# Token embedding, tanh recurrence, gating and a top-1 mixture-of-experts layer

A Trainium2 kernel in raw Bass, and a series of changes to it. Each change is traced through the code, then its result is given.

Each of the five engines runs its own program, and named semaphores alone order them. The kernel gathers and normalises embedding rows, then runs a tanh recurrence on 16 lanes of 32 positions in parallel, each lane warmed up by 48 earlier steps. The vector engine tests whether neighbouring lanes meet within `TOL`; if `agree_i` is 0, the tensor and scalar engines recompute the states chunk by chunk through `piece`. Gating, a second normalisation and routing follow, and rows are scattered by expert into 23 blocks of 128. `pipelined` then runs the expert blocks on four engines as an unrolled prologue, a two-step `Fori` and a tail, with buffers alternating by `u`.

## The inputs

The reference program's inputs, by name, type and shape:

~~~text
x: int32 [4, 512]
L0_tok_W: float32 [128, 50257]
L0_attn_A: float32 [128, 128]
L0_attn_B: float32 [128, 128]
L0_attn_C: float32 [128, 128]
L0_attn_Wg: float32 [128, 128]
L0_attn_bg: float32 [128]
L0_attn_Wo: float32 [128, 128]
L0_attn_bo: float32 [128]
L0_ffn_gate_w: float32 [8, 128]
L0_ffn_w1: float32 [8, 512, 128]
L0_ffn_w2: float32 [8, 128, 512]
L0_ffn_w3: float32 [8, 512, 128]
L0_ffn_sw1: float32 [512, 128]
L0_ffn_sw2: float32 [128, 512]
~~~

## The kernel

This version passes the check below.

~~~python
from contextlib import ExitStack
import numpy as np
import concourse.bass as bass
from concourse import mybir
P = 128
BATCH, SEQ = 4, 512
EXPERTS, INNER = 8, 512
CHUNK = 32
CHUNKS = SEQ // CHUNK
WARM = 48
COLS = CHUNKS * BATCH
PADC = 2 * BATCH
XW = COLS + PADC
STEPS = WARM + CHUNK
MAIN = (1 + WARM) * COLS
TILES = BATCH * SEQ // P
GROUPS = TILES // 4
GC = 4 * P
IC = INNER // P
BLOCKS = TILES + EXPERTS - 1
ROW = P + 2
NO_ROW = 4096
EPS = 1e-5
TOL = 2.0 ** -18
F32 = mybir.dt.float32
I32 = mybir.dt.int32
ALU = mybir.AluOpType
ACT = mybir.ActivationFunctionType
AX = mybir.AxisListType
C_IDENT, C_RANK, C_ONES, C_REV, C_CARRY, C_BLOCK, C_EPS, C_POW = 0, 128, 256, 384, 512, 640, 824, 840
C_END = 856
def shape_constants():
    c = np.zeros((P, C_END), np.float32)
    j = np.arange(P)
    c[:, C_IDENT:C_IDENT + P] = np.eye(P)
    c[:, C_RANK:C_RANK + P] = -(j[:, None] >= j[None, :]).astype(np.float32)
    c[:, C_ONES:C_ONES + P] = 1.0
    c[:, C_REV:C_REV + P] = np.tile(EXPERTS - np.arange(EXPERTS), TILES)
    c[:, C_CARRY:C_CARRY + P] = np.tile(np.arange(TILES) > 0, EXPERTS)
    c[:, C_BLOCK:C_BLOCK + BLOCKS * EXPERTS] = np.repeat(np.arange(BLOCKS), EXPERTS)
    c[:, C_EPS:C_EPS + TILES] = EPS
    c[:, C_POW:C_POW + TILES] = -0.5
    return c
def row_ids():
    q, t = np.arange(P)[:, None], np.arange(TILES)[None, :]
    pos = (q // BATCH % CHUNKS) * CHUNK + 2 * t + q // COLS
    return np.stack([(q % BATCH) * SEQ + pos, t * P + q], -1).astype(np.int32)
def build(nc, tok, ids, consts, emb, sq, bg, bo, gate, w1, w3, w2, sw1, sw2, out, dispatch, resid):
    with ExitStack() as ctx:
        def sb(name, shape, dt=F32):
            return ctx.enter_context(nc.sbuf_tensor(name, shape, dt))
        def sem(name):
            return ctx.enter_context(nc.semaphore(name))
        bank = [ctx.enter_context(nc.psum_tensor(f"bank{i}", [P, 512], F32)) for i in range(8)]
        tok_sb = sb("tok_sb", [P, TILES], I32)
        cst = sb("cst", [P, C_END])
        sq_sb = sb("sq_sb", [P, 5, P])
        bg_sb = sb("bg_sb", [P, 1])
        half_bg = sb("half_bg", [P, 1])
        bo_sb = sb("bo_sb", [P, P])
        gate_sb = sb("gate_sb", [P, EXPERTS])
        w1_sb = sb("w1_sb", [P, EXPERTS * INNER])
        w3_sb = sb("w3_sb", [P, EXPERTS * INNER])
        w2_sb = sb("w2_sb", [P, EXPERTS * INNER])
        sw1_sb = sb("sw1_sb", [P, INNER])
        sw2_sb = sb("sw2_sb", [P, IC, P])
        ident = cst[:, C_IDENT:C_IDENT + P]
        ones = cst[:, C_ONES:C_ONES + P]
        at, bt, ct, wgt, wot = (sq_sb[:, i, :] for i in range(5))
        emb_rows = sb("emb_rows", [P, TILES, P])
        stats = sb("stats", [P, TILES, 6])
        meanvar = sb("meanvar", [P, TILES, 2])
        vareps = sb("vareps", [P, TILES])
        rstd = sb("rstd", [P, TILES])
        norm_rows = sb("norm_rows", [P, TILES, P])
        x_in = sb("x_in", [P, CHUNK * XW])
        states = sb("states", [P, (1 + STEPS) * COLS])
        piece = sb("piece", [P, CHUNK, BATCH])
        diff = sb("diff", [P, COLS - BATCH])
        diff2 = sb("diff2", [P, COLS - BATCH])
        close = sb("close", [P, COLS - BATCH])
        close_row = sb("close_row", [P, 1])
        agree = sb("agree", [1, 1])
        agree_i = sb("agree_i", [1, 1], I32)
        resid_bo = sb("resid_bo", [P, TILES, P])
        hid = sb("hid", [P, 2, GC])
        gate_t = sb("gate_t", [P, 2, GC])
        gated = sb("gated", [P, 2, GC])
        attn_out = sb("attn_out", [P, TILES, P])
        stats2 = sb("stats2", [P, TILES, 6])
        meanvar2 = sb("meanvar2", [P, TILES, 2])
        vareps2 = sb("vareps2", [P, TILES])
        rstd2 = sb("rstd2", [P, TILES])
        rows = sb("rows", [P, TILES, ROW])
        x_ffn = sb("x_ffn", [P, TILES * P])
        ET = EXPERTS * TILES
        top = sb("top", [P, TILES])
        is_top = sb("is_top", [P, ET])
        rev_top = sb("rev_top", [P, ET])
        first_rev = sb("first_rev", [P, TILES])
        onehot = sb("onehot", [P, ET])
        upto = sb("upto", [P, ET])
        place = sb("place", [P, ET])
        place_all = sb("place_all", [P, ET])
        place_own = sb("place_own", [P, ET])
        blocks_i0 = sb("blocks_i0", [P, EXPERTS], I32)
        blocks_i = sb("blocks_i", [P, EXPERTS], I32)
        blocks_end = sb("blocks_end", [P, EXPERTS])
        blocks_start = sb("blocks_start", [P, EXPERTS])
        slot_f = sb("slot_f", [P, TILES])
        slot_i = sb("slot_i", [P, TILES], I32)
        past = sb("past", [1, BLOCKS * EXPERTS])
        block_expert_f = sb("block_expert_f", [1, BLOCKS])
        block_expert = sb("block_expert", [1, BLOCKS], I32)
        fill = sb("fill", [P, ROW])
        ids_all = sb("ids_all", [P, BLOCKS, 2])
        act_sh = sb("act_sh", [P, 2, IC, GC])
        base = sb("base", [P, TILES, P])
        xblk = sb("xblk", [P, 2, P])
        xblk_t = sb("xblk_t", [P, 2, P])
        silu = sb("silu", [P, 2, INNER])
        prod = sb("prod", [P, 2, INNER])
        prod_t = sb("prod_t", [P, 2, INNER])
        idb = [sb(f"idb{i}", [P, 2], I32) for i in range(2)]
        res_blk = [sb(f"res_blk{i}", [P, P]) for i in range(2)]
        out_blk = [sb(f"out_blk{i}", [P, P]) for i in range(2)]
        tok_in, small_in, weights_in = sem("tok_in"), sem("small_in"), sem("weights_in")
        sh_weights_in = sem("sh_weights_in")
        ids_in, filled, fill_stored = sem("ids_in"), sem("filled"), sem("fill_stored")
        gathered = [sem(f"gathered{g}") for g in range(GROUPS)]
        dve_step, pool_step = sem("dve_step"), sem("pool_step")
        var_ready, rstd_ready, norm_ready = sem("var_ready"), sem("rstd_ready"), sem("norm_ready")
        norm_turned, x_ready, pads_zero = sem("norm_turned"), sem("x_ready"), sem("pads_zero")
        pre_ready, state_ready = sem("pre_ready"), sem("state_ready")
        close_ready, close_turned, agree_ready = sem("close_ready"), sem("close_turned"), sem("agree_ready")
        seq_pre, seq_state, seq_kept = sem("seq_pre"), sem("seq_state"), sem("seq_kept")
        bg_ready, resid_ready = sem("bg_ready"), sem("resid_ready")
        c_done, hid_ready, wg_done, tanh_ready, gated_ready, wo_done, attn_ready = (
            sem(n) for n in ("c_done", "hid_ready", "wg_done", "tanh_ready", "gated_ready", "wo_done", "attn_ready"))
        var2_ready, rstd2_ready, rows_ready, rows_turned, xffn_ready, logits_done = (
            sem(n) for n in ("var2_ready", "rstd2_ready", "rows_ready", "rows_turned", "xffn_ready", "logits_done"))
        onehot_ready, counts_done, slots_ready, experts_ready = (
            sem(n) for n in ("onehot_ready", "counts_done", "slots_ready", "experts_ready"))
        dispatched = sem("dispatched")
        up_done, gelu_done, down_done, base_ready, base_stored = (
            sem(n) for n in ("up_done", "gelu_done", "down_done", "base_ready", "base_stored"))
        all_ids_in = sem("all_ids_in")
        xblk_in = [sem(f"xblk_in{i}") for i in range(2)]
        res_in = [sem(f"res_in{i}") for i in range(2)]
        out_stored = [sem(f"out_stored{i}") for i in range(2)]
        id_copied, blk_turned, xt_ready, h_done, silu_ready, prod_ready, prod_turned, prodt_ready, y_done, outb_ready = (
            sem(n) for n in ("id_copied", "blk_turned", "xt_ready", "h_done", "silu_ready", "prod_ready",
                             "prod_turned", "prodt_ready", "y_done", "outb_ready"))
        res_zero, first_id_copied = sem("res_zero"), sem("first_id_copied")
        block = ctx.enter_context(nc.Block())
        def pipelined(eng, body, lag):
            lo = lag if lag % 2 == 0 else lag + 1
            hi = lo + (BLOCKS - lo) // 2 * 2
            for k in range(lo):
                body(k, k % 2, k)
            with eng.Fori(0, (hi - lo) // 2) as m:
                for u in range(2):
                    body(m * 2 + (lo + u), u, None)
            for k in range(hi, BLOCKS + lag):
                body(k, k % 2, k)
        def pair_count(k, u, unit):
            return (k - u) * (unit // 2) + unit
        @block.sync
        def _(sp):
            sp.dma_start(tok_sb[:], tok).then_inc(tok_in, 16)
            sp.dma_start(cst[:], consts).then_inc(small_in, 16)
            sp.dma_start(sq_sb[:], sq).then_inc(small_in, 16)
            sp.dma_start(bg_sb[:], bg).then_inc(small_in, 16)
            sp.dma_start(bo_sb[:], bo.to_broadcast([P, P])).then_inc(small_in, 16)
            sp.dma_start(gate_sb[:], gate).then_inc(small_in, 16)
            sp.dma_start(rows[:].bitcast(I32)[:, :, P:ROW], ids).then_inc(ids_in, 16)
            sp.wait_ge(filled, 2)
            sp.dma_start(dispatch.rearrange("(k p) c -> p k c", p=P),
                         fill[:].unsqueeze(1).to_broadcast([P, BLOCKS, ROW])).then_inc(fill_stored, 16)
            sp.dma_start(sw1_sb[:], sw1).then_inc(sh_weights_in, 16)
            sp.dma_start(sw2_sb[:], sw2).then_inc(sh_weights_in, 16)
            sp.dma_start(w1_sb[:], w1).then_inc(weights_in, 16)
            sp.dma_start(w3_sb[:], w3).then_inc(weights_in, 16)
            sp.dma_start(w2_sb[:], w2).then_inc(weights_in, 16)
            sp.wait_ge(dispatched, 16 * TILES)
            sp.dma_start(ids_all[:], dispatch.rearrange("(k p) c -> p k c", p=P)[:, :, P:ROW]).then_inc(all_ids_in, 16)
            def load_block(k, u, static):
                if static is None or static >= 2:
                    sp.wait_ge(blk_turned, k - 1)
                sp.dma_start(xblk[:, u, :], dispatch[bass.ds(k * P, P), 0:P]).then_inc(xblk_in[u], 16)
            for k in range(2):
                load_block(k, k, k)
            for g in range(GROUPS):
                sp.wait_ge(base_ready, g + 1)
                sp.dma_start(resid.rearrange("(t p) d -> p t d", p=P)[:, 4 * g:4 * g + 4, :],
                             base[:, 4 * g:4 * g + 4, :]).then_inc(base_stored, 16)
            with sp.Fori(0, (BLOCKS - 3) // 2) as m:
                for u in range(2):
                    load_block(m * 2 + (2 + u), u, None)
            load_block(BLOCKS - 1, (BLOCKS - 1) % 2, BLOCKS - 1)
            for u in range(2):
                sp.wait_ge(out_stored[u], 16 * len(range(u, BLOCKS, 2)))
        @block.gpsimd
        def _(pool):
            pool.wait_ge(tok_in, 16)
            for t in range(TILES):
                pool.indirect_dma_start(out=emb_rows[:, t, :], out_offset=None, in_=emb,
                                        in_offset=bass.IndirectOffsetOnAxis(ap=tok_sb[:, t:t + 1], axis=0),
                                        ).then_inc(gathered[t // 4], 16)
            pool.memset(fill[:, 0:P], 0.0).then_inc(filled, 1)
            pool.memset(fill[:].bitcast(I32)[:, P:ROW], NO_ROW).then_inc(filled, 1)
            pool.wait_ge(small_in, 80)
            for g in range(GROUPS):
                ts = slice(4 * g, 4 * g + 4)
                pool.wait_ge(var_ready, g + 1)
                pool.tensor_tensor(rstd[:, ts], vareps[:, ts], cst[:, C_POW:C_POW + 4], ALU.pow).then_inc(rstd_ready, 1)
            for g in range(GROUPS):
                ts = slice(4 * g, 4 * g + 4)
                pool.tensor_tensor(resid_bo[:, ts, :], emb_rows[:, ts, :],
                                   bo_sb[:].unsqueeze(1).to_broadcast([P, 4, P]), ALU.add).then_inc(resid_ready, 1)
            for i in range(2):
                pool.memset(res_blk[i][:], 0.0).then_inc(res_zero, 1)
            for g in range(GROUPS):
                ts = slice(4 * g, 4 * g + 4)
                pool.wait_ge(var2_ready, g + 1)
                pool.tensor_tensor(rstd2[:, ts], vareps2[:, ts], cst[:, C_POW:C_POW + 4], ALU.pow).then_inc(rstd2_ready, 1)
            pool.wait_ge(fill_stored, 16)
            pool.wait_ge(ids_in, 16)
            pool.wait_ge(rows_ready, TILES)
            pool.wait_ge(slots_ready, 1)
            for t in range(TILES):
                pool.indirect_dma_start(out=dispatch, out_offset=bass.IndirectOffsetOnAxis(ap=slot_i[:, t:t + 1], axis=0),
                                        in_=rows[:, t, :], in_offset=None).then_inc(dispatched, 16)
            pool.wait_ge(all_ids_in, 16)
            pool.wait_ge(res_zero, 2)
            last_row = pool.to_reg(TILES * P - 1)
            def step(k, u, static):
                if static is None or static < BLOCKS:
                    if static is None or static >= 2:
                        pool.wait_ge(out_stored[u], pair_count(k - 2, u, 16))
                    pool.tensor_copy(idb[u][:], ids_all[:].bitcast(I32).rearrange("p k c -> p (k c)")[:, bass.ds(k * 2, 2)]
                                     ).then_inc(first_id_copied if static == 0 else id_copied, 1)
                    pool.wait_ge(base_stored, 16 * GROUPS)
                    if static == 0:
                        pool.wait_ge(first_id_copied, 1)
                    else:
                        pool.wait_ge(id_copied, k)
                    pool.indirect_dma_start(out=res_blk[u][:], out_offset=None, in_=resid,
                                            in_offset=bass.IndirectOffsetOnAxis(ap=idb[u][:, 1:2], axis=0),
                                            bounds_check=last_row, oob_is_err=False).then_inc(res_in[u], 16)
                if static is None or static >= 1:
                    pool.wait_ge(all_ids_in, 16)
                    pool.wait_ge(outb_ready, k)
                    pool.indirect_dma_start(out=out, out_offset=bass.IndirectOffsetOnAxis(ap=idb[1 - u][:, 0:1], axis=0),
                                            in_=out_blk[1 - u][:], in_offset=None,
                                            bounds_check=last_row, oob_is_err=False).then_inc(out_stored[1 - u], 16)
            pipelined(pool, step, 1)
        @block.tensor
        def _(pe):
            pe.wait_ge(small_in, 80)
            for g in range(GROUPS):
                if g >= 2:
                    pe.wait_ge(x_ready, g - 1)
                for i in range(4):
                    t = 4 * g + i
                    pe.wait_ge(norm_ready, t + 1)
                    mm = pe.transpose(bank[g % 2][:, i * P:(i + 1) * P], norm_rows[:, t, :], ident)
                mm.then_inc(norm_turned, 1)
            pe.wait_ge(x_ready, GROUPS)
            pe.wait_ge(pads_zero, 1)
            for i in range(STEPS):
                shift = -((i - WARM) // CHUNK)
                p = (i - WARM) % CHUNK
                x_at = p * XW + PADC - shift * BATCH
                pre = bank[i % 2][:, 0:COLS]
                pe.matmul(pre, bt, x_in[:, x_at:x_at + COLS], start=True, stop=False)
                pe.wait_ge(state_ready, i + 1)
                pe.matmul(pre, at, states[:, i * COLS:(i + 1) * COLS], start=False, stop=True).then_inc(pre_ready, 1)
            pe.wait_ge(close_ready, 1)
            pe.transpose(bank[2][0:1, 0:P], close_row[:, 0:1], ident).then_inc(close_turned, 1)
            pe.wait_ge(agree_ready, 1)
            ok = pe.value_load(agree_i[0:1, 0:1], min_val=0, max_val=1)
            with pe.If(ok == 0):
                with pe.Fori(0, CHUNKS) as c:
                    for p in range(CHUNK):
                        pre = bank[p % 2][:, 0:BATCH]
                        pe.matmul(pre, bt, x_in[:, bass.ds(c * BATCH + (p * XW + PADC), BATCH)], start=True, stop=False)
                        pe.wait_ge(seq_state, c * CHUNK + (p + 1))
                        pe.matmul(pre, at, piece[:, (p - 1) % CHUNK, :], start=False, stop=True).then_inc(seq_pre, 1)
                pe.wait_ge(seq_kept, CHUNKS)
            pe.wait_ge(state_ready, 1 + STEPS)
            for s in range(GROUPS + 4):
                if s < GROUPS:
                    g = s
                    if g >= 2:
                        pe.wait_ge(hid_ready, g - 1)
                    pe.matmul(bank[g % 2][:], ct, states[:, MAIN + g * GC:MAIN + (g + 1) * GC], start=True, stop=True
                              ).then_inc(c_done, 1)
                if 0 <= s - 1 < GROUPS:
                    g = s - 1
                    pe.wait_ge(hid_ready, g + 1)
                    if g >= 2:
                        pe.wait_ge(tanh_ready, g - 1)
                    pe.matmul(bank[2 + g % 2][:], wgt, hid[:, g % 2, :], start=True, stop=True).then_inc(wg_done, 1)
                if 0 <= s - 2 < GROUPS:
                    g = s - 2
                    pe.wait_ge(gated_ready, g + 1)
                    if g >= 2:
                        pe.wait_ge(attn_ready, g - 1)
                    for i in range(4):
                        mm = pe.matmul(bank[4 + g % 2][:, i * P:(i + 1) * P], gated[:, g % 2, i * P:(i + 1) * P], wot,
                                       start=True, stop=True)
                    mm.then_inc(wo_done, 1)
                if 0 <= s - 4 < GROUPS:
                    g = s - 4
                    if g >= 1:
                        pe.wait_ge(xffn_ready, g)
                    for i in range(4):
                        pe.wait_ge(rows_ready, 4 * g + i + 1)
                        mm = pe.transpose(bank[6][:, i * P:(i + 1) * P], rows[:, 4 * g + i, 0:P], ident)
                    mm.then_inc(rows_turned, 1)
                    pe.wait_ge(xffn_ready, g + 1)
                    for i in range(4):
                        t = 4 * g + i
                        mm = pe.matmul(bank[7][:, t * EXPERTS:(t + 1) * EXPERTS], x_ffn[:, t * P:(t + 1) * P], gate_sb[:],
                                       start=True, stop=True)
                    if g == GROUPS - 1:
                        mm.then_inc(logits_done, 1)
            def up(g):
                for i in range(IC):
                    n = g * IC + i
                    if n >= 2:
                        pe.wait_ge(gelu_done, n - 1)
                    pe.matmul(bank[n % 2][:], sw1_sb[:, i * P:(i + 1) * P], x_ffn[:, g * GC:(g + 1) * GC],
                              start=True, stop=True).then_inc(up_done, 1)
            def down(g):
                pe.wait_ge(gelu_done, (g + 1) * IC)
                if g >= 2:
                    pe.wait_ge(base_ready, g - 1)
                for t in range(4):
                    for i in range(IC):
                        mm = pe.matmul(bank[2 + g % 2][:, t * P:(t + 1) * P], act_sh[:, g % 2, i, t * P:(t + 1) * P],
                                       sw2_sb[:, i, :], start=(i == 0), stop=(i == IC - 1))
                mm.then_inc(down_done, 1)
            pe.wait_ge(sh_weights_in, 32)
            up(0)
            pe.wait_ge(onehot_ready, 1)
            pe.matmul(bank[4][:, 0:P], ones, onehot[:], start=True, stop=True)
            pe.matmul(bank[5][:, 0:P], cst[:, C_RANK:C_RANK + P], onehot[:], start=True, stop=True).then_inc(counts_done, 1)
            up(1)
            down(0)
            up(2)
            down(1)
            up(3)
            down(2)
            down(3)
            pe.wait_ge(weights_in, 48)
            pe.wait_ge(experts_ready, 1)
            pe.wait_ge(base_ready, GROUPS)
            def turn_block(k, u):
                pe.wait_ge(xblk_in[u], pair_count(k, u, 16))
                pe.transpose(bank[5][:, 0:P], xblk[:, u, :], ident).then_inc(blk_turned, 1)
            def step(k, u, static):
                live = lambda d: static is None or 0 <= static - d < BLOCKS
                if live(0):
                    e = pe.value_load(block_expert[0:1, bass.ds(k, 1)], min_val=0, max_val=EXPERTS - 1)
                    pe.wait_ge(xt_ready, k + 1)
                    if static is None or static >= 2:
                        pe.wait_ge(prod_ready, k - 1)
                    pe.matmul(bank[u][:], xblk_t[:, u, :], w1_sb[:, bass.ds(e * INNER, INNER)], start=True, stop=True
                              ).then_inc(h_done, 1)
                    pe.matmul(bank[2 + u][:], xblk_t[:, u, :], w3_sb[:, bass.ds(e * INNER, INNER)], start=True, stop=True
                              ).then_inc(h_done, 1)
                if live(-1):
                    turn_block(k + 1, 1 - u)
                if live(1):
                    pe.wait_ge(prod_ready, k)
                    if static is None or static >= 2:
                        pe.wait_ge(prodt_ready, k - 1)
                    for i in range(IC):
                        mm = pe.transpose(bank[4][:, i * P:(i + 1) * P], prod[:, 1 - u, i * P:(i + 1) * P], ident)
                    mm.then_inc(prod_turned, 1)
                if live(2):
                    e2 = pe.value_load(block_expert[0:1, bass.ds(k - 2, 1)], min_val=0, max_val=EXPERTS - 1)
                    pe.wait_ge(prodt_ready, k - 1)
                    if static is None or static >= 3:
                        pe.wait_ge(outb_ready, k - 2)
                    for i in range(IC):
                        mm = pe.matmul(bank[6][:, 0:P], prod_t[:, u, i * P:(i + 1) * P],
                                       w2_sb[:, bass.ds(e2 * INNER + i * P, P)], start=(i == 0), stop=(i == IC - 1))
                    mm.then_inc(y_done, 1)
            turn_block(0, 0)
            pipelined(pe, step, 2)
        @block.scalar
        def _(act):
            for g in range(GROUPS):
                act.wait_ge(norm_turned, g + 1)
                dst = x_in[:, 8 * g * XW:(8 * g + 8) * XW].rearrange("h (p k) -> h p k", k=XW)[:, :, PADC:XW]
                act.activation(dst, bank[g % 2][:].rearrange("h (p k) -> h p k", k=COLS), ACT.Copy).then_inc(x_ready, 1)
            for i in range(STEPS):
                act.wait_ge(pre_ready, i + 1)
                act.activation(states[:, (i + 1) * COLS:(i + 2) * COLS], bank[i % 2][:, 0:COLS], ACT.Tanh
                               ).then_inc(state_ready, 1)
            act.wait_ge(agree_ready, 1)
            ok = act.value_load(agree_i[0:1, 0:1], min_val=0, max_val=1)
            with act.If(ok == 0):
                with act.Fori(0, CHUNKS) as c:
                    for p in range(CHUNK):
                        act.wait_ge(seq_pre, c * CHUNK + (p + 1))
                        act.activation(piece[:, p, :], bank[p % 2][:, 0:BATCH], ACT.Tanh).then_inc(seq_state, 1)
                    act.wait_ge(seq_state, c * CHUNK + (CHUNK + 1))
                    act.activation(states[:, MAIN:].rearrange("h (p k) -> h p k", k=COLS)[:, :, bass.ds(c * BATCH, BATCH)],
                                   piece[:], ACT.Copy).then_inc(seq_kept, 1)
            act.wait_ge(bg_ready, 1)
            for s in range(GROUPS + 2):
                if s < GROUPS:
                    g = s
                    act.wait_ge(wg_done, g + 1)
                    if g >= 2:
                        act.wait_ge(gated_ready, g - 1)
                    act.activation(gate_t[:, g % 2, :], bank[2 + g % 2][:], ACT.Tanh, bias=half_bg[:, 0:1], scale=0.5
                                   ).then_inc(tanh_ready, 1)
                if s >= 2:
                    g = s - 2
                    act.wait_ge(rows_turned, g + 1)
                    act.activation(x_ffn[:, g * GC:(g + 1) * GC], bank[6][:], ACT.Copy).then_inc(xffn_ready, 1)
            for n in range(GROUPS * IC):
                g, i = divmod(n, IC)
                act.wait_ge(up_done, n + 1)
                if g >= 2:
                    act.wait_ge(down_done, g - 1)
                act.activation(act_sh[:, g % 2, i, :], bank[n % 2][:], ACT.Gelu).then_inc(gelu_done, 1)
            def step(k, u, static):
                if static is None or static < BLOCKS:
                    act.wait_ge(h_done, k * 2 + 1)
                    if static is None or static >= 2:
                        act.wait_ge(prod_ready, k - 1)
                    act.activation(silu[:, u, :], bank[u][:], ACT.Silu).then_inc(silu_ready, 1)
                if static is None or static >= 1:
                    act.wait_ge(prod_turned, k)
                    if static is None or static >= 3:
                        act.wait_ge(y_done, k - 2)
                    act.activation(prod_t[:, 1 - u, :], bank[4][:], ACT.Copy).then_inc(prodt_ready, 1)
            pipelined(act, step, 1)
        @block.vector
        def _(dve):
            n_step = [0]
            def then_wait(ins):
                n_step[0] += 1
                ins.then_inc(dve_step, 1)
                dve.wait_ge(dve_step, n_step[0])
            dve.memset(states[:, 0:COLS], 0.0)
            dve.memset(piece[:, CHUNK - 1, :], 0.0).then_inc(seq_state, 1)
            dve.memset(x_in[:].rearrange("h (p k) -> h p k", k=XW)[:, :, 0:PADC], 0.0).then_inc(pads_zero, 1)
            dve.memset(diff[:], 0.0).then_inc(state_ready, 1)
            dve.wait_ge(small_in, 80)
            dve.tensor_scalar(half_bg[:], bg_sb[:], 0.5, None, ALU.mult).then_inc(bg_ready, 1)
            def statistics(src, st, mv, ve, g, ready):
                for t in range(4 * g, 4 * g + 4):
                    ins = dve.bn_stats(st[:, t, :], src[:, t, :])
                then_wait(ins)
                for t in range(4 * g, 4 * g + 4):
                    ins = dve.bn_aggr(mv[:, t, :], st[:, t, :])
                then_wait(ins)
                ts = slice(4 * g, 4 * g + 4)
                dve.tensor_scalar(ve[:, ts], mv[:, ts, 1], EPS, None, ALU.add).then_inc(ready, 1)
            def normalise(dst, src, mv, rs, g, rs_ready, ready):
                dve.wait_ge(rs_ready, g + 1)
                for t in range(4 * g, 4 * g + 4):
                    dve.tensor_scalar(dst[:, t, 0:P], src[:, t, :], mv[:, t, 0:1], rs[:, t:t + 1],
                                      ALU.subtract, ALU.mult).then_inc(ready, 1)
            for g in range(GROUPS):
                dve.wait_ge(gathered[g], 64)
                statistics(emb_rows, stats, meanvar, vareps, g, var_ready)
            for g in range(GROUPS):
                normalise(norm_rows, emb_rows, meanvar, rstd, g, rstd_ready, norm_ready)
            dve.wait_ge(state_ready, 1 + STEPS)
            then_wait(dve.tensor_tensor(diff[:], states[:, MAIN - COLS + BATCH:MAIN],
                                        states[:, STEPS * COLS:(1 + STEPS) * COLS - BATCH], ALU.subtract))
            then_wait(dve.tensor_tensor(diff2[:], diff[:], diff[:], ALU.mult))
            then_wait(dve.tensor_scalar(close[:], diff2[:], TOL * TOL, None, ALU.is_le))
            dve.tensor_reduce(close_row[:], close[:], AX.X, ALU.min).then_inc(close_ready, 1)
            dve.wait_ge(close_turned, 1)
            then_wait(dve.tensor_reduce(agree[:], bank[2][0:1, 0:P], AX.X, ALU.min))
            dve.tensor_copy(agree_i[:], agree[:]).then_inc(agree_ready, 1)
            for s in range(GROUPS + 3):
                if s < GROUPS:
                    g = s
                    dve.wait_ge(c_done, g + 1)
                    if g >= 2:
                        dve.wait_ge(wg_done, g - 1)
                        dve.wait_ge(gated_ready, g - 1)
                    dve.tensor_copy(hid[:, g % 2, :], bank[g % 2][:]).then_inc(hid_ready, 1)
                if 0 <= s - 1 < GROUPS:
                    g = s - 1
                    dve.wait_ge(tanh_ready, g + 1)
                    dve.wait_ge(hid_ready, g + 1)
                    if g >= 2:
                        dve.wait_ge(wo_done, g - 1)
                    dve.scalar_tensor_tensor(out=gated[:, g % 2, :], in0=gate_t[:, g % 2, :], scalar=1.0,
                                             in1=hid[:, g % 2, :], op0=ALU.add, op1=ALU.mult).then_inc(gated_ready, 1)
                if 0 <= s - 2 < GROUPS:
                    g = s - 2
                    ts = slice(4 * g, 4 * g + 4)
                    dve.wait_ge(wo_done, g + 1)
                    dve.wait_ge(resid_ready, g + 1)
                    dve.scalar_tensor_tensor(out=attn_out[:, ts, :], in0=bank[4 + g % 2][:].rearrange("q (t d) -> q t d", t=4),
                                             scalar=0.5, in1=resid_bo[:, ts, :], op0=ALU.mult, op1=ALU.add
                                             ).then_inc(attn_ready, 1)
                    dve.wait_ge(attn_ready, g + 1)
                    statistics(attn_out, stats2, meanvar2, vareps2, g, var2_ready)
                if 0 <= s - 3 < GROUPS:
                    normalise(rows, attn_out, meanvar2, rstd2, s - 3, rstd2_ready, rows_ready)
            te = lambda ap: ap.rearrange("q (t e) -> q t e", e=EXPERTS)
            et = lambda ap: ap.rearrange("q (e t) -> q t e", e=EXPERTS)
            over = lambda ap: ap.unsqueeze(2).to_broadcast([P, TILES, EXPERTS])
            logits = bank[7][:, 0:ET]
            rev = cst[:, C_REV:C_REV + ET]
            dve.wait_ge(logits_done, 1)
            then_wait(dve.tensor_reduce(top[:], te(logits), AX.X, ALU.max))
            then_wait(dve.tensor_tensor(te(is_top[:]), te(logits), over(top[:]), ALU.is_ge))
            then_wait(dve.tensor_tensor(rev_top[:], is_top[:], rev, ALU.mult))
            then_wait(dve.tensor_reduce(first_rev[:], te(rev_top[:]), AX.X, ALU.max))
            dve.tensor_tensor(et(onehot[:]), te(rev), over(first_rev[:]), ALU.is_equal).then_inc(onehot_ready, 1)
            dve.wait_ge(counts_done, 1)
            dve.wait_ge(onehot_ready, 1)
            then_wait(dve.tensor_tensor_scan(upto[:], cst[:, C_CARRY:C_CARRY + ET], bank[4][:, 0:ET], 0.0,
                                             ALU.mult, ALU.add))
            then_wait(dve.tensor_tensor(place[:], bank[5][:, 0:ET], upto[:], ALU.add))
            counts = upto[:].rearrange("q (e t) -> q e t", e=EXPERTS)[:, :, TILES - 1]
            then_wait(dve.tensor_scalar(blocks_i0[:], counts, float(P - 1), None, ALU.add))
            then_wait(dve.tensor_scalar(blocks_i[:], blocks_i0[:], 7, None, ALU.logical_shift_right))
            then_wait(dve.tensor_tensor_scan(blocks_end[:], cst[:, C_ONES:C_ONES + EXPERTS], blocks_i[:], 0.0,
                                             ALU.mult, ALU.add))
            then_wait(dve.tensor_tensor(blocks_start[:], blocks_end[:], blocks_i[:], ALU.subtract))
            e_t = lambda ap: ap.rearrange("q (e t) -> q e t", e=EXPERTS)
            then_wait(dve.scalar_tensor_tensor(out=e_t(place_all[:]),
                                               in0=blocks_start[:].unsqueeze(2).to_broadcast([P, EXPERTS, TILES]),
                                               scalar=float(P), in1=e_t(place[:]), op0=ALU.mult, op1=ALU.add))
            then_wait(dve.tensor_tensor(place_own[:], place_all[:], onehot[:], ALU.mult))
            then_wait(dve.tensor_reduce(slot_f[:], et(place_own[:]), AX.X, ALU.add))
            dve.tensor_copy(slot_i[:], slot_f[:]).then_inc(slots_ready, 1)
            k_e = lambda ap: ap.rearrange("q (k e) -> q k e", e=EXPERTS)
            then_wait(dve.tensor_tensor(k_e(past[:]), k_e(cst[0:1, C_BLOCK:C_BLOCK + BLOCKS * EXPERTS]),
                                        blocks_end[0:1, :].unsqueeze(1).to_broadcast([1, BLOCKS, EXPERTS]), ALU.is_ge))
            then_wait(dve.tensor_reduce(block_expert_f[:], k_e(past[:]), AX.X, ALU.add))
            dve.tensor_scalar(block_expert[:], block_expert_f[:], float(EXPERTS - 1), None, ALU.min
                              ).then_inc(experts_ready, 1)
            for g in range(GROUPS):
                ts = slice(4 * g, 4 * g + 4)
                dve.wait_ge(down_done, g + 1)
                dve.tensor_tensor(base[:, ts, :], bank[2 + g % 2][:].rearrange("q (t d) -> q t d", t=4),
                                  attn_out[:, ts, :], ALU.add).then_inc(base_ready, 1)
            def take_turned(k, u):
                dve.wait_ge(blk_turned, k + 1)
                dve.tensor_copy(xblk_t[:, u, :], bank[5][:, 0:P]).then_inc(xt_ready, 1)
            def step(k, u, static):
                live = lambda d: static is None or 0 <= static - d < BLOCKS
                if live(-1):
                    take_turned(k + 1, 1 - u)
                if live(0):
                    dve.wait_ge(silu_ready, k + 1)
                    dve.wait_ge(h_done, k * 2 + 2)
                    if static is None or static >= 2:
                        dve.wait_ge(prod_turned, k - 1)
                    dve.tensor_tensor(prod[:, u, :], bank[2 + u][:], silu[:, u, :], ALU.mult).then_inc(prod_ready, 1)
                if live(2):
                    dve.wait_ge(y_done, k - 1)
                    dve.wait_ge(res_in[u], pair_count(k - 2, u, 16))
                    if static is None or static >= 4:
                        dve.wait_ge(out_stored[u], pair_count(k - 4, u, 16))
                    dve.tensor_tensor(out_blk[u][:], bank[6][:, 0:P], res_blk[u][:], ALU.add).then_inc(outb_ready, 1)
            take_turned(0, 0)
            pipelined(dve, step, 2)
_ARGS = ("tok", "ids", "consts", "emb", "sq", "bg", "bo", "gate", "w1", "w3", "w2", "sw1", "sw2")
def kernel(x, L0_tok_W, L0_attn_A, L0_attn_B, L0_attn_C, L0_attn_Wg, L0_attn_bg, L0_attn_Wo, L0_attn_bo,
           L0_ffn_gate_w, L0_ffn_w1, L0_ffn_w2, L0_ffn_w3, L0_ffn_sw1, L0_ffn_sw2):
    import concourse.bacc as bacc
    from concourse.bass_utils import run_bass_kernel_spmd
    row = np.ascontiguousarray
    tok = np.asarray(x).reshape(BATCH, CHUNKS, TILES, 2).transpose(3, 1, 0, 2).reshape(P, TILES)
    arrays = {
        "tok": row(tok),
        "ids": row_ids(),
        "consts": shape_constants(),
        "emb": row(np.asarray(L0_tok_W).T),
        "sq": row(np.stack([np.asarray(w).T for w in (L0_attn_A, L0_attn_B, L0_attn_C, L0_attn_Wg, L0_attn_Wo)], 1)),
        "bg": row(np.asarray(L0_attn_bg).reshape(P, 1)),
        "bo": row(np.asarray(L0_attn_bo).reshape(1, P)),
        "gate": row(np.asarray(L0_ffn_gate_w).T),
        "w1": row(np.asarray(L0_ffn_w1).transpose(2, 0, 1).reshape(P, EXPERTS * INNER)),
        "w3": row(np.asarray(L0_ffn_w3).transpose(2, 0, 1).reshape(P, EXPERTS * INNER)),
        "w2": row(np.asarray(L0_ffn_w2).reshape(EXPERTS, P, IC, P).transpose(3, 0, 2, 1).reshape(P, EXPERTS * INNER)),
        "sw1": row(np.asarray(L0_ffn_sw1).T),
        "sw2": row(np.asarray(L0_ffn_sw2).reshape(P, IC, P).transpose(2, 1, 0)),
    }
    nc = bacc.Bacc("TRN2", target_bir_lowering=False, num_devices=1)
    aps = [nc.dram_tensor(n, arrays[n].shape, mybir.dt.from_np(arrays[n].dtype), kind="ExternalInput").ap()
           for n in _ARGS]
    out = nc.dram_tensor("out", (BATCH * SEQ, P), F32, kind="ExternalOutput").ap()
    dispatch = nc.dram_tensor("dispatch", (BLOCKS * P, ROW), F32).ap()
    resid = nc.dram_tensor("resid", (TILES * P, P), F32).ap()
    build(nc, *aps, out, dispatch, resid)
    got = run_bass_kernel_spmd(nc, [arrays], core_ids=[0])
    return got.results[0]["out"].reshape(BATCH, SEQ, P)
~~~

## The check

Each version is built for the chip and then run in the instruction-level simulator with its race detector on. The run must end, and the outputs must be finite and agree with the reference within bounds. A version can fail by a data race (a PSUM bank conflict among them), a semaphore race, a deadlock, NaN or inf, wrong values, a read of memory that it has not written, or a refusal by the build. The simulator fills memory that was never written with NaN and refuses most reads of bytes that still belong to an earlier tile.

## Change 1, to the kernel above

~~~diff
--- before.py
+++ after.py
@@ -239,12 +239,10 @@
                     if static is None or static >= 2:
                         pool.wait_ge(out_stored[u], pair_count(k - 2, u, 16))
                     pool.tensor_copy(idb[u][:], ids_all[:].bitcast(I32).rearrange("p k c -> p (k c)")[:, bass.ds(k * 2, 2)]
-                                     ).then_inc(first_id_copied if static == 0 else id_copied, 1)
+                                     ).then_inc(id_copied, 1)
+                    copies = k + 1 if static is not None else pool.snap(k + 1)
                     pool.wait_ge(base_stored, 16 * GROUPS)
-                    if static == 0:
-                        pool.wait_ge(first_id_copied, 1)
-                    else:
-                        pool.wait_ge(id_copied, k)
+                    pool.wait_ge(id_copied, copies)
                     pool.indirect_dma_start(out=res_blk[u][:], out_offset=None, in_=resid,
                                             in_offset=bass.IndirectOffsetOnAxis(ap=idb[u][:, 1:2], axis=0),
                                             bounds_check=last_row, oob_is_err=False).then_inc(res_in[u], 16)
~~~

The change counts every copy into `idb[u]`, the first included, on `id_copied`, and waits for `k + 1`, snapped inside the loop. Two things are to be checked: whether `pool.snap(k + 1)` yields the current step's count in both unrolled halves of each iteration, and whether `id_copied` reaches `k + 1` only when step `k`'s copy has landed, before the gather reads `idb[u][:, 1:2]`.

In the loop `k` is `m * 2 + (lo + u)` with `lo` equal to 2, so the two halves of a trip ask for 2m + 3 and 2m + 4. `pool.snap(k + 1)` stands inside the body, so each half has its own snap and each trip evaluates it from the current `m`. The static steps 0, 1 and 22 use the integers 1, 2 and 23; step 23 makes no copy and no such wait.

`id_copied` is raised only by this copy, by one per step. When step `k` reaches its wait, exactly k + 1 copies have been issued, and the next one lies behind the wait. A count of k + 1 therefore needs all of them, the one into `idb[u]` included. The Trainium skill's GPSIMD page says that an instruction completes when its writes have landed in SBUF and all eight cores are done. The gather stands after the wait, so it reads finished offsets. The copy stands before the wait and needs nothing behind it, so the wait ends.

Verdict: it passes the check.

Result: the version passed the check.

## Change 2, to the kernel above

~~~diff
--- before.py
+++ after.py
@@ -21,7 +21,7 @@
 ROW = P + 2
 NO_ROW = 4096
 EPS = 1e-5
-TOL = 2.0 ** -18
+TOL = 0.0
 F32 = mybir.dt.float32
 I32 = mybir.dt.int32
 ALU = mybir.AluOpType
@@ -154,7 +154,7 @@
         res_zero, first_id_copied = sem("res_zero"), sem("first_id_copied")
         block = ctx.enter_context(nc.Block())
         def pipelined(eng, body, lag):
-            lo = lag if lag % 2 == 0 else lag + 1
+            lo = 4
             hi = lo + (BLOCKS - lo) // 2 * 2
             for k in range(lo):
                 body(k, k % 2, k)
@@ -411,6 +411,7 @@
                     act.wait_ge(seq_state, c * CHUNK + (CHUNK + 1))
                     act.activation(states[:, MAIN:].rearrange("h (p k) -> h p k", k=COLS)[:, :, bass.ds(c * BATCH, BATCH)],
                                    piece[:], ACT.Copy).then_inc(seq_kept, 1)
+                    act.wait_ge(seq_kept, c + 1)
             act.wait_ge(bg_ready, 1)
             for s in range(GROUPS + 2):
                 if s < GROUPS:
~~~

The change sets `TOL` to zero, unrolls four steps in `pipelined`, and has the scalar engine wait for `seq_kept` at `c + 1` after each chunk's copy. Two things are to be checked: whether that wait orders the read of `piece` before the next chunk's `ACT.Tanh` writes it and is always satisfied, and whether `lo = 4` leaves every engine's steps and semaphore counts matched.

`seq_kept` starts at zero and is raised once per chunk, by the `ACT.Copy` that reads all of `piece`. After chunk `c` it reaches c + 1 exactly when that copy has completed, because the following copy lies behind the wait. The next trip's `ACT.Tanh` on `piece[:, 0, :]` also lies behind it, so the read comes first. The copy itself needs `seq_state` at 32c + 33: one increment from the vector engine and 32 per chunk. It completes, so the wait ends, and after chunk 15 the tensor engine finds its 16. Whichever value of `ok` the zero tolerance gives, the states are ordered.

With 23 blocks and `lo = 4`, `hi` is 22: steps 0 to 3, nine trips for 4 to 21, a tail from 22, with `k % 2` equal to `u` throughout. Step 2 leaves out the scalar engine's `y_done` and the tensor engine's `outb_ready`, and steps 2 and 3 leave out the vector engine's `out_stored`; as loop steps these waits would ask for zero. Steps 2 and 3 keep every increment, so the counts match.

Verdict: it passes the check.

Result: the version passed the check.

## Change 3, on top of change 1

~~~diff
--- before.py
+++ after.py
@@ -151,7 +151,7 @@
         id_copied, blk_turned, xt_ready, h_done, silu_ready, prod_ready, prod_turned, prodt_ready, y_done, outb_ready = (
             sem(n) for n in ("id_copied", "blk_turned", "xt_ready", "h_done", "silu_ready", "prod_ready",
                              "prod_turned", "prodt_ready", "y_done", "outb_ready"))
-        res_zero, first_id_copied = sem("res_zero"), sem("first_id_copied")
+        res_zero = sem("res_zero")
         block = ctx.enter_context(nc.Block())
         def pipelined(eng, body, lag):
             lo = lag if lag % 2 == 0 else lag + 1
@@ -240,9 +240,8 @@
                         pool.wait_ge(out_stored[u], pair_count(k - 2, u, 16))
                     pool.tensor_copy(idb[u][:], ids_all[:].bitcast(I32).rearrange("p k c -> p (k c)")[:, bass.ds(k * 2, 2)]
                                      ).then_inc(id_copied, 1)
-                    copies = k + 1 if static is not None else pool.snap(k + 1)
                     pool.wait_ge(base_stored, 16 * GROUPS)
-                    pool.wait_ge(id_copied, copies)
+                    pool.wait_ge(id_copied, k + 1)
                     pool.indirect_dma_start(out=res_blk[u][:], out_offset=None, in_=resid,
                                             in_offset=bass.IndirectOffsetOnAxis(ap=idb[u][:, 1:2], axis=0),
                                             bounds_check=last_row, oob_is_err=False).then_inc(res_in[u], 16)
~~~

The change removes the semaphore `first_id_copied` and the snapped `copies`, and passes `k + 1` directly to the wait on `id_copied`. Two things are to be checked: whether `pool.wait_ge(id_copied, k + 1)` compares against the current step's value in static and loop steps alike, and whether that count proves the copy into `idb[u]` complete before `indirect_dma_start` reads its offsets.

`k` is a Python integer in steps 0, 1, 22 and 23, and `m * 2 + (2 + u)` in the ten trips of the loop. `k + 1` is then an integer or an expression in `m`, the kind that `pool.wait_ge(outb_ready, k)` in the same body and `pe.wait_ge(xt_ready, k + 1)` already use. It comes from the loop variable, so the halves ask for 3 and 4 in the first trip and for 21 and 22 in the last. No remaining line names `first_id_copied`; in the version it starts from, both the increment and the wait already use `id_copied`.

The copies run in steps 0 to 22, and each `.then_inc(id_copied, 1)` is attached to the copy itself, so it fires on completion. While copy `k` is unfinished at most `k` increments can have arrived, because the copy after it is issued behind this wait. The gather that takes `idb[u][:, 1:2]` follows the wait, and the scatter that takes column 0 of that buffer comes one step later, so both read the finished copy.

Verdict: it passes the check.

Result: the version passed the check.

## Change 4, to the kernel above

~~~diff
--- before.py
+++ after.py
@@ -7,7 +7,7 @@
 EXPERTS, INNER = 8, 512
 CHUNK = 32
 CHUNKS = SEQ // CHUNK
-WARM = 48
+WARM = 16
 COLS = CHUNKS * BATCH
 PADC = 2 * BATCH
 XW = COLS + PADC
@@ -411,6 +411,7 @@
                     act.wait_ge(seq_state, c * CHUNK + (CHUNK + 1))
                     act.activation(states[:, MAIN:].rearrange("h (p k) -> h p k", k=COLS)[:, :, bass.ds(c * BATCH, BATCH)],
                                    piece[:], ACT.Copy).then_inc(seq_kept, 1)
+                    act.wait_ge(seq_kept, c + 1)
             act.wait_ge(bg_ready, 1)
             for s in range(GROUPS + 2):
                 if s < GROUPS:
~~~

The change shortens the warm-up from 48 steps to 16 and adds a scalar-engine wait on `seq_kept` after each chunk's copy in the fallback. Two things are to be checked: whether the fallback, if `agree_i` selects it, orders every read of `piece` before its next write, and whether `shift`, `MAIN`, `STEPS` and the `diff` slices still address the right columns of `x_in` and `states`.

In the fallback each chunk's `ACT.Copy` waits for `seq_state` at 32c + 33, reads all of `piece` and raises `seq_kept` to c + 1. The added wait for that count stands between the copy and the next trip's first `ACT.Tanh`, so the read ends before `piece[:, 0, :]` is written. The other reader is the tensor engine: slot `p` is read by the matmul of the following step, whose `seq_pre` increment the scalar engine has awaited long before it rewrites the slot.

With `WARM = 16`, `STEPS` is 48 and `MAIN` is 17 × 64 = 1088, and `states` has 3136 columns, so `states[:, MAIN:]` keeps its 2048. Steps 0 to 15 get `shift` 1 and `p` 16 to 31; `x_at` is 72p + 4, so lane 0 reads zeroed padding and lane `c` reads lane `c - 1`. Later steps start at 72p + 8. The `diff` slices are columns 1028 to 1087 and 3072 to 3131: lanes 1 to 15 after 16 steps against lanes 0 to 14 after 48, the same positions. With `agree_i` at 1 every lane starts within `TOL` of its neighbour's end; with 0 the fallback computes the states in order.

Verdict: it passes the check.

Result: the version passed the check.

## Change 5, to the kernel above

~~~diff
--- before.py
+++ after.py
@@ -154,7 +154,7 @@
         res_zero, first_id_copied = sem("res_zero"), sem("first_id_copied")
         block = ctx.enter_context(nc.Block())
         def pipelined(eng, body, lag):
-            lo = lag if lag % 2 == 0 else lag + 1
+            lo = 4
             hi = lo + (BLOCKS - lo) // 2 * 2
             for k in range(lo):
                 body(k, k % 2, k)
~~~

The change makes `pipelined` unroll its first four steps on every engine, whatever the lag, and start its loop at step four. Two things are to be checked: whether prologue, `Fori` and tail run each step exactly once with `u` equal to `k % 2`, and whether the waits that `static` skips or keeps in steps two and three still protect `idb`, `prod_t` and `out_blk`.

`BLOCKS` is 23, so with `lo = 4` the bound `hi` is 4 + 18 = 22 on each of the four engines that call `pipelined`. The prologue runs steps 0 to 3, the loop makes nine trips with `k = m * 2 + (4 + u)`, which is 4 to 21, and the tail runs from 22 to 22 + `lag`. Each step runs once, and since 4 is even `u` equals `k % 2`. The sync program has its own `Fori` and is untouched.

Steps 2 and 3 now carry a number in `static`. For `idb`, `static >= 2` keeps the wait for `out_stored[u]` at 16, the store of block `k - 2`. For `prod_t`, step 2 fills slot 1 for the first time and skips `y_done`; step 3 refills slot 0 and waits for `y_done` at 1. For `out_blk`, steps 2 and 3 are the first writes of the two buffers, so no store is outstanding; step 4 waits for 16. The tensor engine's step 2 skips `outb_ready`, which as a loop step would ask for zero. `live` is true at offsets -1 to 2 in both steps, so no increment is lost.

Verdict: it passes the check.

Result: the version passed the check.

## Change 6, on top of change 3

~~~diff
--- before.py
+++ after.py
@@ -486,7 +486,6 @@
                     dve.wait_ge(c_done, g + 1)
                     if g >= 2:
                         dve.wait_ge(wg_done, g - 1)
-                        dve.wait_ge(gated_ready, g - 1)
                     dve.tensor_copy(hid[:, g % 2, :], bank[g % 2][:]).then_inc(hid_ready, 1)
                 if 0 <= s - 1 < GROUPS:
                     g = s - 1
~~~

The change removes the vector engine's wait on `gated_ready` before it copies a new group from PSUM into `hid[:, g % 2, :]`. Two things are to be checked: whether the `scalar_tensor_tensor` of group `g - 2` is ordered to finish reading that `hid` slot before the copy writes it, group 2 included, and whether `wg_done` at `g - 1` covers the tensor engine's read of the same slot.

On the vector queue, `s = 1` ends with the `scalar_tensor_tensor` of group 0, which reads `hid[:, 0, :]` and raises `gated_ready`. The next instruction, at `s = 2`, is the copy of group 2 into the same slot, behind `c_done` at 3 and `wg_done` at 1. The tensor engine raises `c_done` to 3 after waiting, within this loop, for `hid_ready` at 1 only; its own wait for `gated_ready` at 1 comes later in that turn. So neither count depends on the group 0 read having finished. Queue order does not supply it either: the Trainium skill's VectorE page says the drain between instructions is no fence and an instruction that is not held starts earlier.

`wg_done` at 1 means that the matmul with `wgt` has finished reading `hid[:, 0, :]`, which covers the tensor engine. It is already true before the vector engine's read begins, because that read waits for `tanh_ready` at 1 and the scalar engine raises this only after `wg_done` reached 1. The write of `hid[:, 0, :]` for group 2 thus races with the group 0 read.

Verdict: it fails with a data race.

Result: the version failed with a data race.

~~~text
RaceCondition: Single-core race (core 0)
WRITE(hid) without proper synchronization with prior op READ(hid) which is DVE instruction #66, but this WRITE is only synchronized with DVE instructions through #64.
Prior Instruction I-2088 : DVE TensorScalarPtr wait:S[hid_ready]>=1 out=[dt.float32@gated_set:[[1024, 128], [1, 512]]] in=[dt.float32@gate_t_set:[[1024, 128], [1, 512]], 1, dt.float32@hid_set:[[1024, 128], [1, 512]]] op0=AluOpType.add reverse0=False op1=AluOpType.mult reverse1=False apply_transpose=False is_tensor_scalar_addr=False is_scalar_tensor_tensor=True is_tensor_tensor_scan=False negate_second_output=False  update:S[gated_ready]++1
Current Instruction I-2091 : DVE TensorCopy wait:S[wg_done]>=1 out=[dt.float32@hid_set:[[1024, 128], [1, 512]]] in=[dt.float32@bank0_set:[[512, 128], [1, 512]]]  update:S[hid_ready]++1
~~~
